# A change to a kernel

A Trainium2 kernel in raw Bass. Each change is traced through the code before it is run; then its result is given, and at the end why.

## The inputs

From the reference program:

~~~python
kernel_name = 'mk_cond_seq_d4_seqx_r4_77bd22'
~~~

The reference program's inputs, by name, type and shape:

~~~text
x: float32 [32, 256, 288]
cond_1152: float32 [32, 288]
L0_cond_w_mod: float32 [288, 1728]
L0_cond_b_mod: float32 [1728]
L0_cond_w_qkv: float32 [288, 864]
L0_cond_b_qkv: float32 [864]
L0_cond_g_q: float32 [18]
L0_cond_g_k: float32 [18]
L0_cond_w_proj: float32 [288, 288]
L0_cond_b_proj: float32 [288]
L0_cond_w1: float32 [288, 1152]
L0_cond_b1: float32 [1152]
L0_cond_w2: float32 [1152, 288]
L0_cond_b2: float32 [288]
L1_cond_qkv_w: float32 [288, 864]
L1_cond_qkv_b: float32 [864]
L1_cond_out_w: float32 [288, 288]
L1_cond_out_b: float32 [288]
L1_cond_w1: float32 [288, 1152]
L1_cond_b1: float32 [1152]
L1_cond_w2: float32 [1152, 288]
L1_cond_b2: float32 [288]
L1_cond_ada_w: float32 [288, 1728]
L1_cond_ada_b: float32 [1728]
L2_cond_w_qkv: float32 [288, 864]
L2_cond_b_qkv: float32 [864]
L2_cond_w_proj: float32 [288, 288]
L2_cond_b_proj: float32 [288]
L2_cond_qn_g: float32 [18]
L2_cond_qn_b: float32 [18]
L2_cond_kn_g: float32 [18]
L2_cond_kn_b: float32 [18]
L2_cond_w1: float32 [288, 1152]
L2_cond_b1: float32 [1152]
L2_cond_w2: float32 [1152, 288]
L2_cond_b2: float32 [288]
L2_cond_w_ada: float32 [288, 1728]
L2_cond_b_ada: float32 [1728]
L3_cond_P: float32 [288, 64]
L3_cond_W: float32 [2016, 288]
L3_cond_b: float32 [2016]
~~~

## The kernel

This version passes the check below. Parts that the changes do not touch are left out, as marked.

~~~python
from contextlib import ExitStack
import numpy as np
import concourse.bass as bass
from concourse import mybir
F32 = mybir.dt.float32
F32R = mybir.dt.float32r
I32 = mybir.dt.int32
ALU = mybir.AluOpType
ACT = mybir.ActivationFunctionType
AX = mybir.AxisListType
B, T, D = 32, 256, 288
H, HD = 16, 18
F = 4 * D
LAYERS = 3
P = 128
NT = T // P
# ... lines 17 to 31 stand in the diff
    r_e=16, r_T=2, r_x=2, r_z=1, r_zs=1, r_y=1, r_ys=1, r_o=2, r_x3=2,
)
def upto(name, run, k):
    return run * PER_RUN[name] + k
def build(nc, t):
    with ExitStack() as ctx:
        def sb(name, shape, dt=F32, at=ctx):
            return at.enter_context(nc.sbuf_tensor(name, shape, dt))
        def ps(name, shape):
            return ctx.enter_context(nc.psum_tensor(name, shape, F32))
        def sem(name):
            return ctx.enter_context(nc.semaphore(name))
        s = {name: sem(name) for name in PER_RUN}
        def wait(eng, name, run, k):
            value = upto(name, run, k)
            if not (isinstance(value, int) and value <= 0):
                eng.wait_ge(s[name], value)
        S = ps("S", [P, 4, 512])
        ABANK = [ps("A0", [P, 512]), ps("A1", [P, 512])]
        MBANK = [ps("M0", [P, 512]), ps("M1", [P, 512])]
        ident = sb("ident", [P, P])
# ... lines 53 to 60 left out
        wqkv = [sb(f"wqkv_{h}", [KP, KC, 3 * D], F32R) for h in ("hi", "lo")]
        wo = [sb(f"wo_{h}", [KP, KC, D], F32R) for h in ("hi", "lo")]
        w1 = [sb(f"w1_{h}", [KP, KC, F], F32R) for h in ("hi", "lo")]
        w2 = [sb(f"w2_{h}", [P, FM, D], F32R) for h in ("hi", "lo")]
        bqkv = sb("bqkv", [P, 3 * D])
        gam = sb("gam", [P, 2 * HD])
        bet = sb("bet", [P, 2 * HD])
# ... lines 68 to 75 left out
        amod = sb("amod", [KP, 6])
        oraw = sb("oraw", [P, 4, T])
# ... lines 78 to 90 stand in the diff
        on = flat[:, 4 * NT * D:5 * NT * D].rearrange("p (t d) -> p t d", t=NT)
# ... lines 92 to 98 stand in the diff
        veA = sb("veA", [P, NT])
        sm = sb("sm", [P, 64])
        nv = sb("nv", [P, 64])
        na = sb("na", [P, 64])
        ny = sb("ny", [P, 64])
# ... lines 104 to 134 left out
        set_done = sem("set_done")
# ... lines 136 to 149 left out
        V_RING = 2
# ... lines 151 to 154 left out
        def load_m(sp, layer, cs):
            for c in cs:
                ap, rows, cols, _ = m_chunks(layer)[c]
                if c >= V_RING:
                    sp.wait_ge(v_lo, layer * NCH + c - V_RING + 1)
                to = vst[c % V_RING][0:rows, 0:cols]
                if len(ap.shape) == 3:
                    to = to.rearrange("p (k n) -> p k n", k=ap.shape[1])
# ... lines 163 to 169 left out
        def high_m(act, layer, cs):
            for c in cs:
                _, rows, cols, to = m_chunks(layer)[c]
                act.wait_ge(v_in[c % V_RING], 16 * (layer * NCH // V_RING + c // V_RING + 1))
                act.activation(to[0], vst[c % V_RING][0:rows, 0:cols], ACT.Identity).then_inc(v_hi, 1)
        def low_m(pool, layer, cs):
            for c in cs:
                _, rows, cols, to = m_chunks(layer)[c]
# ... lines 178 to 185 left out
        def center(dve, columns, rows):
            by_head = columns.rearrange("p (h d) -> p h d", d=HD)
# ... lines 188 to 204 left out
        for layer in range(LAYERS):
# ... lines 206 to 209 left out
            rot = layer == LAYERS - 1
            eps = QK_EPS[layer]
            early = (0,) if eps is None else (0, 1)
            w = t[layer]
            def qk_run(n):
# ... lines 215 to 221 stand in the diff
                slot(None, None, first)
                slot(first, None, first + 1)
                slot(first + 1, first, first + 2)
                with eng.Fori(start, last - 1) as n:
# ... lines 226 to 235 left out
            with ExitStack() as lc:
                block = lc.enter_context(nc.Block())
                @block.sync
                def _(sp):
# ... lines 240 to 278 left out
                    for to, ap in parameter_loads:
                        sp.dma_start(to, ap).then_inc(p_in, 16)
                    load_m(sp, layer, range(V_RING))
                    slots(sp, slot)
                    sp.wait_ge(s["m_out"], upto("m_out", last, 0))
# ... lines 284 to 295 stand in the diff
                    def M_mod(n):
                        wait(pool, "m_xf", n, 0)
                        pool.tensor_copy(mmod[:, :], modT[:, layer, 6:12, bass.ds(n - first, 1)].rearrange("p c b -> p (c b)")).then_inc(s["m_mod"], 1)
                    def A_rstd(n):
# ... lines 300 to 302 left out
                        pool.tensor_scalar(veA[:, :], mvA[:, :, 1], 1.0, 1e-6, ALU.mult, ALU.add).then_inc(s["a_ve"], 1)
# ... lines 304 to 378 left out
                def _(act):
# ... lines 380 to 390 left out
                    def M_gelu(n, f):
                        wait(act, "m_h", n, f + 1)
                        if f == 0:
                            wait(act, "m_xl", n, 1)
                        if f >= 2:
                            wait(act, "m_hl", n, f - 1)
                        for i in range(min(2, FM - 2 * f)):
                            op = act.activation(hf[:, f % 2, i * T:(i + 1) * T], MBANK[f % 2][:, i * T:(i + 1) * T],
                                                ACT.Gelu if rot else ACT.Gelu_apprx_tanh, bias=b1T[:, 2 * f + i:2 * f + i + 1])
                        op.then_inc(s["m_hf"], 1)
# ... lines 401 to 442 stand in the diff
                        wait(act, "a_nT", n, 2)
                        act.activation(oh[:, 2, :], ABANK[1][0:KP, 0:T], ACT.Identity).then_inc(s["a_oh"], 1)
                    def R_x(n):
                        b = n - first
                        wait(act, "r_T", b, 1)
                        act.activation(xf2[:, 0:2, :].rearrange("p m c -> p (m c)"), MBANK[1][0:KP, :], ACT.Identity).then_inc(s["r_x"], 1)
                        wait(act, "r_T", b, 2)
                        act.activation(xf2[:, 2, :], MBANK[0][0:KP, 0:T], ACT.Identity).then_inc(s["r_x"], 1)
                    def R_z(n):
                        wait(act, "r_z", n - first, 1)
                        act.activation(zT[:, :], MBANK[1][0:ROT, 0:T], ACT.Identity).then_inc(s["r_zs"], 1)
                    def R_y(n):
                        wait(act, "r_y", n - first, 1)
                        act.activation(yT[:, :], MBANK[0][0:ROT, 0:T], ACT.Identity).then_inc(s["r_ys"], 1)
                    def slot(a, m, p):
# ... lines 458 to 464 left out
                            M_xf(m)
# ... lines 466 to 497 stand in the diff
                        elif rot and m is not None:
                            R_x(m)
                            R_z(m)
                            R_y(m)
                        if a is not None and m is None:
                            high_m(act, layer, (NCH - 1,))
                        if a is not None:
                            load_table(a, 1, ACT.Gelu if rot else ACT.Gelu_apprx_tanh)
                            A_ohi(a)
                    slots(act, slot)
# ... lines 508 to 514 stand in the diff
                    def own(op):
                        op.then_inc(dve_step, 1)
                        state["k"] += 1
                        dve.wait_ge(dve_step, state["from"] + state["k"])
# ... lines 519 to 555 left out
                    def A_xf(n, c):
# ... lines 557 to 561 left out
                        dve.tensor_scalar(xf[:, c, :], MBANK[1][0:KP, (c % 2) * T:(c % 2 + 1) * T], amod[:, 3 + c:4 + c],
                                          amod[:, c:c + 1], ALU.mult, ALU.add).then_inc(s["a_xf"], 1)
                    def A_xl(n):
                        wait(dve, "a_qkv", n, 0)
                        wait(dve, "a_xh", n, 1)
                        dve.tensor_tensor(xl[:, :, :], xf, xh[:, :, :].bitcast(F32), ALU.subtract).then_inc(s["a_xl"], 1)
                    def M_xl(n):
                        wait(dve, "m_h", n, 0)
                        wait(dve, "m_xh", n, 3)
                        dve.tensor_tensor(xl2[:, :, :], xf2, xh2[:, :, :].bitcast(F32), ALU.subtract).then_inc(s["m_xl"], 1)
# ... lines 572 to 583 stand in the diff
                    def A_heads_sum(n):
                        wait(dve, "a_sq", qk_run(n), 1)
                        own(dve.tensor_reduce(nv[:, :], sq.rearrange("p (g d) -> p g d", d=HD), AX.X, ALU.add))
                    def A_heads_rstd(n):
                        own(dve.tensor_scalar(nv[:, :], nv[:, :], 1.0 / HD, eps, ALU.mult, ALU.add))
                        own(dve.tensor_scalar(ny[:, :].bitcast(I32), nv[:, :].bitcast(I32), 1, None, ALU.logical_shift_right))
                        own(dve.tensor_scalar(ny[:, :].bitcast(I32), ny[:, :].bitcast(I32), -1.0, float(NEWTON_MAGIC), ALU.mult, ALU.add))
                        for _ in range(3):
                            own(dve.scalar_tensor_tensor(out=na[:, :], in0=ny[:, :], scalar=-0.5, in1=ny[:, :], op0=ALU.mult, op1=ALU.mult))
# ... lines 593 to 633 stand in the diff
                        dve.tensor_tensor(hl[:, 2 * f:2 * f + m, :].rearrange("p m c -> p (m c)"), hf[:, f % 2, 0:m * T],
                                          hh[:, 2 * f:2 * f + m, :].rearrange("p m c -> p (m c)").bitcast(F32),
                                          ALU.subtract).then_inc(s["m_hl"], 1)
                    def A_max(n, p):
                        wait(dve, "a_S", n, p + 1)
                        if p == 0:
                            wait(dve, "a_nm", n, 0)
                        r = 2 * (p % 2)
# ... lines 642 to 656 stand in the diff
                        wait(dve, "a_pv", n, 2 * i + 2)
                        dve.tensor_copy(oraw[:, 2 * i:2 * i + 2, :].rearrange("p m c -> p (m c)"), ABANK[i][:, :]).then_inc(s["a_o"], 1)
                    def A_out(n):
                        for i in range(NT):
                            wait(dve, "a_oT", n, i + 1)
# ... lines 662 to 672 left out
                        dve.tensor_tensor(ol[:, 2, :], ABANK[1][0:KP, 0:T], oh[:, 2, :].bitcast(F32), ALU.subtract).then_inc(s["a_ol"], 1)
# ... lines 674 to 699 left out
                    def slot(a, m, p):
# ... lines 701 to 710 left out
                        if m is not None:
# ... lines 712 to 718 stand in the diff
                                dve.wait_ge(v_lo, NCH * (layer + 1))
                            M_norm(m)
                        if a is not None:
                            A_qkv(a, (3, 4))
                            if eps is not None:
                                A_heads_sum(a)
# ... lines 725 to 732 stand in the diff
                            wait(dve, "a_pr", last, 0)
                            low_a(dve, layer + 1)
                        if m is not None:
# ... lines 736 to 743 stand in the diff
                                M_hl(m, f)
# ... lines 745 to 764 stand in the diff
                            low_a(dve, layer)
                        if m is not None and rot:
# ... lines 767 to 796 left out
                def _(pe):
# ... lines 798 to 810 left out
                    def A_turn(n, m, part):
                        if part == 0:
                            wait(pe, "a_xn", n, 2)
                            if m is not None:
                                wait(pe, "m_x2", m, 1)
                        else:
                            wait(pe, "a_xf", n, 2)
                        for c in ((0, 1), (2,))[part]:
                            for i in range(NT):
                                op = pe.transpose(MBANK[1][0:KP, (c % 2) * T + i * P:(c % 2) * T + (i + 1) * P],
                                                  xn[:, i, c * KP:(c + 1) * KP], ident[:, :])
                        op.then_inc(s["a_xT"], 1)
                    def A_qkv(n, fills):
                        if fills[0] == 0:
                            wait(pe, "a_xl", n, 1)
                        for f in fills:
                            i, part = (f // 2, f % 2) if f < 4 else (f - 4, 2)
                            if f == 0:
                                wait(pe, "a_ex", n, -1)
                            elif f == 2:
                                wait(pe, "a_ex", n, 0)
                            elif f >= 4:
                                wait(pe, "a_qkvd", n, f - 3)
# ... lines 834 to 908 stand in the diff
                            if i == 0:
                                wait(pe, "a_o", n, 2)
                            for j in range(4):
                                op = pe.transpose(ABANK[i][:, j * P:(j + 1) * P], oraw[:, j, i * P:(i + 1) * P], ident[:, :])
                            op.then_inc(s["a_oT"], 1)
                    def A_turn_n(n):
                        wait(pe, "a_on", n, 2)
# ... lines 916 to 974 left out
                    def R_turn(n, p=None):
                        wait(pe, "m_x2", n, 2)
                        if p is not None:
                            wait(pe, "a_xf", p, 3)
                        turn3(xo, MBANK[::-1], "r_T", n)
                    def R_z(n):
                        wait(pe, "r_x", n - first, 2)
                        for k in range(KC):
                            op = pe.matmul(MBANK[1][0:ROT, 0:T], U[:, k, :], xf2[:, k, :], start=(k == 0), stop=(k == KC - 1))
                        op.then_inc(s["r_z"], 1)
                    def R_y(n):
                        wait(pe, "r_zs", n - first, 1)
                        wait(pe, "r_e", n - first, 16)
                        constant_wait(pe)
                        pe.matmul(MBANK[0][0:ROT, 0:T], eb[:, :], zT[:, :], start=True, stop=True).then_inc(s["r_y"], 1)
# ... lines 990 to 993 left out
                    def slot(a, m, p):
                        def down(i, lo, hi):
                            if m is not None and hi > lo:
                                M_down(m, i, lo, hi)
# ... lines 998 to 1024 left out
                        if eps is not None:
                            here = 18 if rot else 12
                            down(0, 0, here)
                            fills = [lambda f=f: down(0, here + (27 - here) * f // 5, here + (27 - here) * (f + 1) // 5) for f in range(5)]
                            if rot:
                                down(1, 0, 9)
                        elif m is not None:
                            fills = [lambda f=f: M_up(m, f) for f in range(2, 5)] + [lambda: down(0, 0, 12), lambda: down(0, 12, 27)]
# ... lines 1033 to 1092 stand in the diff
    HB = B // 2
    with ExitStack() as ctx:
        def sb(name, shape, dt=F32):
            return ctx.enter_context(nc.sbuf_tensor(name, shape, dt))
# ... lines 1097 to 1102 left out
        WJ = 16
# ... lines 1104 to 1115 left out
        after = sb("after", [P, ROT])
# ... lines 1117 to 1183 left out
        def _(pool):
            made = [0]
            def own(op):
                op.then_inc(const, 1)
                made[0] += 1
                pool.wait_ge(const, made[0])
            def keep(tile, rows, op, value, step=1, tilestep=-1):
                view = tile[rows[0]:rows[1], :]
                own(pool.affine_select(out=view, in_=view, compare_op=op, fill=value, base=0,
                                       pattern=[[tilestep, view.shape[1]]], channel_multiplier=step))
# ... lines 1194 to 1245 left out
        def _(dve):
# ... lines 1247 to 1249 left out
            def basis_step(j):
                count = [0]
                def own(op):
                    op.then_inc(g_step, 1)
                    count[0] += 1
                    dve.wait_ge(g_step, j * GS + count[0])
# ... lines 1256 to 1293 left out
            for c in range(NJ):
# ... lines 1295 to 1297 left out
                for h in range(2):
                    to = Bm[h * ROT:(h + 1) * ROT, :, c * WJ:(c + 1) * WJ]
# ... lines 1300 to 1442 left out
    at = np.zeros((ROT, ROT), np.int64)
    at[iu, ju] = at[ju, iu] = np.arange(iu.size)
# ... lines 1445 to 1451 left out
~~~

## The check

Each version is built for the chip and then run in the instruction-level simulator with its race detector on. The run must end, and the outputs must be finite and agree with the reference within bounds. A version can fail by a data race, a semaphore race, a deadlock, NaN or inf, wrong values, a read of memory that it has not written, or a refusal by the build. The simulator fills memory that was never written with NaN and refuses most reads of bytes that still belong to an earlier tile.

## Change 1, to the kernel above

~~~diff
--- before.py
+++ after.py
@@ -17,15 +17,16 @@
 KC, KP = 3, 96
 FM = F // P
 PAIRS = H // 2
-SLOT = 64
+SLOT = 32
+QUADS = H // 4
 ROT = 64
 SQUARINGS, TAYLOR = 9, 6
 NEWTON_MAGIC = 0x5F3759DF
 QK_EPS = (1e-6, None, 1e-5)
 PER_RUN = dict(
     a_x=16, a_g=16, a_st=1, a_ve=1, a_rs=1, a_xn=2, a_xT=2, a_xf=3, a_xh=1, a_xl=1, a_qkv=6, a_qkvd=6,
-    a_sq=1, a_nrm=1, a_qs=1, a_qh=1, a_kh=2, a_kl=1, a_T=8, a_qT=4, a_kT=4, a_S=16, a_mx=8,
-    a_nm=1, a_T2=4, a_q2a=2, a_q2d=2, a_ex=8, a_pv=4, a_o=2, a_oT=2, a_on=2, a_nT=2, a_oh=2, a_ol=2,
+    a_sq=1, a_nrm=1, a_T=4, a_qhi=2, a_khi=2, a_qlo=2, a_klo=2, a_S=12, a_mx=8,
+    a_nm=1, a_nmT=1, a_nmc=1, a_ex=8, a_pv=4, a_o=2, a_oT=2, a_on=2, a_nT=2, a_oh=2, a_ol=2,
     a_pr=2, a_prd=2, a_gb=1, a_xa=1, a_x1=2, a_warm=2,
     m_g=16, m_bn=2, m_st=1, m_ve=1, m_rs=1, m_xn=2, m_gb=1, m_xb=1, m_xT=2, m_xf=3, m_xh=3, m_xl=1, m_h=5,
     m_hf=5, m_hh=5, m_hl=5, m_y=2, m_x2=2, m_out=16, m_mod=1, a_mod=1,
@@ -78,13 +79,17 @@
         xf = oraw[0:KP, 0:3, :]
         xh = sb("xh", [KP, KC, T], F32R)
         xl = sb("xl", [KP, KC, T], F32R)
-        qs = sb("qs", [P, NT, H, SLOT], F32R)
-        ks = sb("ks", [P, NT, H, SLOT], F32R)
+        qs = sb("qs", [P, NT, H, SLOT])
+        ks = sb("ks", [P, NT, H, SLOT])
         V = sb("V", [P, NT, H, 32])
-        qT = sb("qT", [P, PAIRS, T], F32R)
-        oh, ol = (qT[0:KP, KC * i:KC * i + KC, :] for i in range(2))
-        kT = sb("kT", [P, PAIRS, T], F32R)
-        pT = sb("pT", [P, 4, 2, 512])
+        qT = sb("qT", [P, 2, QUADS, T], F32R)
+        kT = sb("kT", [P, 2, QUADS, T], F32R)
+        oh, ol = (qT[0:KP, i, 0:KC, :] for i in range(2))
+        nm4 = sb("nm4", [P, NT, 4, SLOT])
+        nmT = sb("nmT", [P, T], F32R)
+        pickf = sb("pickf", [P, QUADS, P])
+        pick = sb("pick", [P, QUADS, P], F32R)
+        pT = sb("pT", [P, 2, 4, 512])
         flat = pT[:, :, :, :].rearrange("p s a c -> p (s a c)")
         qk = flat[:, 0:NT * 2 * D].rearrange("p (t c) -> p t c", t=NT)
         sq = flat[:, NT * 2 * D:2 * NT * 2 * D]
@@ -92,7 +97,6 @@
         arrive = ([flat[0:KP, 3 * D * k:3 * D * (k + 1)] for k in range(KC)]
                   + [flat[0:KP, 9 * D:10 * D], xa[0:KP, 0, :], xa[0:KP, 1, :]])
         mx = sb("mx", [P, PAIRS, 2, NT])
-        nmx = sb("nmx", [P, PAIRS, 2, NT])
         stA = sb("stA", [P, NT, 6])
         mvA = sb("mvA", [P, NT, 2])
         rsA = sb("rsA", [P, NT])
@@ -215,7 +219,7 @@
                 return n - B if layer == 2 else n
             def wait_normed(eng, n):
                 if eps is None:
-                    wait(eng, "a_qkvd", n, 6)
+                    wait(eng, "a_qkvd", n, 4)
                 else:
                     wait(eng, "a_nrm", qk_run(n), 1)
             def slots(eng, slot):
@@ -284,12 +288,19 @@
                 @block.gpsimd
                 def _(pool):
                     def constants():
-                        pool.memset(qs[:, :, :, :].bitcast(F32), 0.0).then_inc(set_done, 1)
-                        pool.memset(ks[:, :, :, :].bitcast(F32), 0.0).then_inc(set_done, 1)
+                        pool.memset(qs[:, :, :, :], 0.0).then_inc(set_done, 1)
+                        pool.memset(ks[:, :, :, :], 0.0).then_inc(set_done, 1)
                         pool.memset(V[:, :, :, :], 0.0).then_inc(set_done, 1)
-                        pool.wait_ge(set_done, 3)
-                        pool.memset(ks[:, :, :, 0:2].bitcast(F32), 1.0).then_inc(set_done, 1)
+                        pool.memset(nm4[:, :, :, :], 0.0).then_inc(set_done, 1)
+                        pool.memset(pickf[:, :, :], 0.0).then_inc(set_done, 1)
+                        pool.wait_ge(set_done, 5)
                         pool.memset(V[:, :, :, 0:1], 1.0).then_inc(set_done, 1)
+                        for r in range(4):
+                            pool.wait_ge(set_done, 6 + r)
+                            pool.affine_select(out=pickf[:, :, :], in_=pickf[:, :, :], compare_op=ALU.not_equal, fill=1.0, base=-(SLOT + 1) * r,
+                                               pattern=[[-4, QUADS], [0, P]], channel_multiplier=1).then_inc(set_done, 1)
+                        pool.wait_ge(set_done, 10)
+                        pool.tensor_scalar(pick[:, :, :], pickf[:, :, :], 1.0, 0.0, ALU.mult, ALU.add).then_inc(set_done, 1)
                     def A_mod(n, layer, first):
                         wait(pool, "a_xf", n, 0)
                         pool.tensor_copy(amod[:, :], modT[:, layer, 0:6, bass.ds(n - first, 1)].rearrange("p c b -> p (c b)")).then_inc(s["a_mod"], 1)
@@ -401,42 +412,25 @@
                     def A_square(n):
                         wait(act, "a_qkvd", n, 4)
                         act.activation(sq, qk.rearrange("p t c -> p (t c)"), ACT.Square).then_inc(s["a_sq"], 1)
-                    def A_hi(n):
-                        wait(act, "a_T", n, 0)
-                        wait_normed(act, n)
-                        for i in range(NT):
-                            kv = qk[:, i, D:2 * D].rearrange("p (h d) -> p h d", h=H)
-                            op = act.activation(ks[:, i, :, 2:2 + HD], kv, ACT.Identity)
-                        op.then_inc(s["a_kh"], 1)
-                        wait(act, "a_T2", n, 0)
-                        for i in range(NT):
-                            qv = qk[:, i, 0:D].rearrange("p (h d) -> p h d", h=H)
-                            op = act.activation(qs[:, i, :, 2 + HD:2 + 2 * HD], qv, ACT.Identity)
-                        op.then_inc(s["a_qh"], 1)
-                        for i in range(NT):
-                            kv = qk[:, i, D:2 * D].rearrange("p (h d) -> p h d", h=H)
-                            op = act.activation(ks[:, i, :, 2 + 2 * HD:2 + 3 * HD], kv, ACT.Identity)
-                        op.then_inc(s["a_kh"], 1)
-                    def A_turned(n, f):
+                    def A_hi(n, f):
                         if f == 0:
                             wait(act, "a_S", n, 0)
                             wait(act, "a_pr", n, 0)
                         wait(act, "a_T", n, 2 * f + 1)
-                        act.activation(qT[:, 2 * f:2 * f + 2, :].rearrange("p m c -> p (m c)"), ABANK[0][:, :], ACT.Identity).then_inc(s["a_qT"], 1)
+                        act.activation(qT[:, 0, 2 * f:2 * f + 2, :].rearrange("p m c -> p (m c)"), ABANK[0][:, :], ACT.Identity).then_inc(s["a_qhi"], 1)
                         wait(act, "a_T", n, 2 * f + 2)
-                        act.activation(kT[:, 2 * f:2 * f + 2, :].rearrange("p m c -> p (m c)"), ABANK[1][:, :], ACT.Identity).then_inc(s["a_kT"], 1)
-                    def A_turned2(n, f):
-                        wait(act, "a_T2", n, f + 1)
-                        act.activation(qT[:, 2 * f:2 * f + 2, :].rearrange("p m c -> p (m c)"), ABANK[f % 2][:, :], ACT.Identity).then_inc(s["a_q2a"], 1)
+                        act.activation(kT[:, 0, 2 * f:2 * f + 2, :].rearrange("p m c -> p (m c)"), ABANK[1][:, :], ACT.Identity).then_inc(s["a_khi"], 1)
+                    def A_shift(n):
+                        wait(act, "a_nmT", n, 1)
+                        act.activation(nmT[:, :], ABANK[0][:, 0:T], ACT.Identity).then_inc(s["a_nmc"], 1)
                     def load_table(n, i, function):
                         wait(act, "a_warm", n, i)
                         act.activation(warm[:, i:i + 1], mhalf[:, 0:1], function).then_inc(s["a_warm"], 1)
-                    def A_exp(n, p):
-                        if p >= 4:
-                            wait(act, "a_pv", n, p // 2 - 1)
-                        wait(act, "a_S", n, PAIRS + p + 1)
-                        r = 2 * (p % 2)
-                        act.activation(pT[:, p % 4, :, :], S[:, r:r + 2, :], ACT.Exp, scale=float(HD) ** -0.5).then_inc(s["a_ex"], 1)
+                    def A_exp(n, g, h):
+                        if g >= 2:
+                            wait(act, "a_pv", n, g - 1)
+                        wait(act, "a_S", n, PAIRS + g + 1)
+                        act.activation(pT[:, g % 2, 2 * h:2 * h + 2, :], S[:, 2 * h:2 * h + 2, :], ACT.Exp, scale=float(HD) ** -0.5).then_inc(s["a_ex"], 1)
                     def A_ohi(n):
                         wait(act, "a_nT", n, 1)
                         act.activation(oh[:, 0:2, :].rearrange("p m c -> p (m c)"), ABANK[0][0:KP, :], ACT.Identity).then_inc(s["a_oh"], 1)
@@ -466,32 +460,26 @@
                         if a is None and m is not None and layer < LAYERS - 1:
                             wait(act, "a_pr", last, 0)
                             high_a(act, layer + 1)
-                        if a is not None and eps is None:
-                            A_hi(a)
                         late = a is not None and eps is None
                         if m is not None:
-                            for f in range(2 if late else 5 if rot else 4):
+                            for f in range(2 if late else 5):
                                 M_gelu(m, f)
-                        if a is not None and eps is not None:
-                            A_hi(a)
-                        if m is not None and not late and not rot:
-                            M_gelu(m, 4)
                         if a is not None:
-                            for f in range(4):
-                                if m is not None and late and f in (1, 3):
-                                    M_gelu(m, 2 + f // 2)
-                                A_turned(a, f)
+                            A_hi(a, 0)
                             if m is not None and late:
+                                M_gelu(m, 2)
+                            A_hi(a, 1)
+                            if m is not None and late:
+                                M_gelu(m, 3)
                                 M_gelu(m, 4)
                             load_table(a, 0, ACT.Exp)
-                            A_turned2(a, 0)
-                            A_turned2(a, 2)
-                            for i in range(PAIRS):
-                                A_exp(a, i)
+                            A_shift(a)
+                            for i in range(2 * QUADS):
+                                A_exp(a, i // 2, i % 2)
                                 if m is not None and rot:
-                                    if i == 4:
+                                    if i == 3:
                                         R_x(m)
-                                    if i == 6:
+                                    if i == 5:
                                         R_z(m)
                                     if i == 7:
                                         R_y(m)
@@ -508,7 +496,7 @@
                 @block.vector
                 def _(dve):
                     STEPS_P = 1
-                    STEPS_A = 4 + (14 if eps is not None else 0) + (1 if rot else 0)
+                    STEPS_A = 1 + (14 if eps is not None else 0) + (1 if rot else 0)
                     STEPS_M = 2
                     base = steps[0]
                     state = {}
@@ -572,12 +560,16 @@
                     def A_qkv(n, fills):
                         if fills[0] == 0:
                             wait(dve, "a_pv", n, 0)
+                            if eps is None:
+                                wait(dve, "a_T", n, 0)
                         for f in fills:
                             wait(dve, "a_qkv", n, f + 1)
                             i, part = (f // 2, f % 2) if f < 4 else (f - 4, 2)
-                            to = qk[:, i, part * D:(part + 1) * D] if part < 2 else V[:, i, :, 1:1 + HD]
                             a, b = S[:, f % 4, 0:D], bqkv[:, part * D:(part + 1) * D]
-                            if part == 2:
+                            if part < 2 and eps is not None:
+                                to = qk[:, i, part * D:(part + 1) * D]
+                            else:
+                                to = (qs[:, i, :, 0:HD], ks[:, i, :, 0:HD], V[:, i, :, 1:1 + HD])[part]
                                 a, b = (z.rearrange("p (h d) -> p h d", h=H) for z in (a, b))
                             dve.tensor_tensor(to, a, b, ALU.add).then_inc(s["a_qkvd"], 1)
                     heads = qk.rearrange("p t c -> p (t c)").rearrange("p (g d) -> p g d", d=HD)
@@ -593,41 +585,36 @@
                             own(dve.tensor_tensor(na[:, :], na[:, :], nv[:, :], ALU.mult))
                             own(dve.scalar_tensor_tensor(out=ny[:, :], in0=na[:, :], scalar=1.5, in1=ny[:, :], op0=ALU.add, op1=ALU.mult))
                     def A_heads_norm(n, m):
-                        own(dve.tensor_tensor(heads, heads, ny[:, :].unsqueeze(2).broadcast_to([P, 64, HD]), ALU.mult))
+                        wait(dve, "a_T", n, 0)
+                        by_head = qk.rearrange("p t (x h d) -> p t x h d", x=2, d=HD)
+                        scale = ny[:, :].rearrange("p (t x h) -> p t x h", t=NT, x=2)
+                        for x in range(2):
+                            for j in range(NT):
+                                to = ks[:, j, :, 0:HD] if x and not rot else by_head[:, j, x]
+                                op = dve.tensor_tensor(to, by_head[:, j, x], scale[:, j, x].unsqueeze(2).broadcast_to([P, H, HD]), ALU.mult)
+                        own(op)
                         if m is not None:
                             M_hl(m, 1)
-                        for table, op in ((gam, ALU.mult),) + (((bet, ALU.add),) if rot else ()):
-                            parts = 2 if rot else 1
+                        if rot:
                             for j in range(NT):
-                                part = qk[:, j, 0:parts * D].rearrange("p (x h d) -> p x h d", h=H, d=HD)
-                                step = dve.tensor_tensor(part, part, table[:, 0:parts * HD].rearrange("p (x d) -> p x d", d=HD)
-                                                         .unsqueeze(2).broadcast_to([P, parts, H, HD]), op)
-                            if table is (bet if rot else gam):
-                                step.then_inc(s["a_nrm"], 1)
-                                wait(dve, "a_nrm", qk_run(n), 1)
-                            else:
-                                own(step)
-                                if m is not None:
-                                    M_hl(m, 2)
-                    def A_halves(n):
-                        wait(dve, "a_T2", n, 0)
-                        wait(dve, "a_qkvd", n, 6)
-                        dve.memset(qs[:, :, :, 0:2].bitcast(F32), 0.0)
-                        for i in range(NT):
-                            qv = qk[:, i, 0:D].rearrange("p (h d) -> p h d", h=H)
-                            op = dve.tensor_copy(qs[:, i, :, 2:2 + HD], qv)
-                        own(op)
-                        for i in range(NT):
-                            qv = qk[:, i, 0:D].rearrange("p (h d) -> p h d", h=H)
-                            op = dve.tensor_tensor(qs[:, i, :, 2 + 2 * HD:2 + 3 * HD], qv, qs[:, i, :, 2:2 + HD].bitcast(F32), ALU.subtract)
-                        op.then_inc(s["a_qs"], 1)
-                        wait(dve, "a_kh", n, 1)
-                        wait(dve, "a_T", n, 0)
-                        for i in range(NT):
-                            op = dve.tensor_tensor(
-                                ks[:, i, :, 2 + HD:2 + 2 * HD], qk[:, i, D:2 * D].rearrange("p (h d) -> p h d", h=H),
-                                ks[:, i, :, 2:2 + HD].bitcast(F32), ALU.subtract)
-                        op.then_inc(s["a_kl"], 1)
+                                part = qk[:, j, 0:2 * D].rearrange("p (x h d) -> p x h d", h=H, d=HD)
+                                step = dve.tensor_tensor(part, part, gam[:, :].rearrange("p (x d) -> p x d", d=HD)
+                                                         .unsqueeze(2).broadcast_to([P, 2, H, HD]), ALU.mult)
+                            own(step)
+                            if m is not None:
+                                M_hl(m, 2)
+                        for x, slots_of in ((0, qs), (1, ks))[0:2 if rot else 1]:
+                            for j in range(NT):
+                                step = dve.tensor_tensor(slots_of[:, j, :, 0:HD], by_head[:, j, x],
+                                                         (bet if rot else gam)[:, x * HD:(x + 1) * HD].unsqueeze(1).broadcast_to([P, H, HD]),
+                                                         ALU.add if rot else ALU.mult)
+                        step.then_inc(s["a_nrm"], 1)
+                    def A_lo(n, f):
+                        for x, (bank, done, hi) in enumerate(((ABANK[0], "a_qlo", "a_qhi"), (ABANK[1], "a_klo", "a_khi"))):
+                            wait(dve, hi, n, f + 1)
+                            t = (qT, kT)[x]
+                            dve.tensor_tensor(t[:, 1, 2 * f:2 * f + 2, :].rearrange("p m c -> p (m c)"), bank[:, :],
+                                              t[:, 0, 2 * f:2 * f + 2, :].rearrange("p m c -> p (m c)").bitcast(F32), ALU.subtract).then_inc(s[done], 1)
                     def M_hl(n, f):
                         wait(dve, "m_hh", n, f + 1)
                         m = min(2, FM - 2 * f)
@@ -642,15 +629,10 @@
                         dve.tensor_reduce(mx[:, p, :, :], S[:, r:r + 2, :].rearrange("p a (t k) -> p a t k", t=NT),
                                           AX.X, ALU.max).then_inc(s["a_mx"], 1)
                     def A_negmax(n):
-                        wait(dve, "a_T", n, 8)
+                        wait(dve, "a_nmT", n, 0)
                         wait(dve, "a_mx", n, PAIRS)
-                        own(dve.tensor_scalar(nmx[:, :, :, :], mx[:, :, :, :], -1.0, None, ALU.mult))
-                        view = nmx[:, :, :, :].rearrange("p q a t -> p t (q a)")
-                        own(dve.tensor_copy(qs[:, :, :, 0], view))
-                        dve.tensor_tensor(qs[:, :, :, 1], view, qs[:, :, :, 0].bitcast(F32), ALU.subtract).then_inc(s["a_nm"], 1)
-                    def A_turned2(n, f):
-                        wait(dve, "a_T2", n, f + 1)
-                        dve.tensor_copy(qT[:, 2 * f:2 * f + 2, :].rearrange("p m c -> p (m c)"), ABANK[f % 2][:, :]).then_inc(s["a_q2d"], 1)
+                        dve.tensor_scalar(nm4[:, :, :, 0:H], mx[:, :, :, :].rearrange("p q a t -> p t (q a)").unsqueeze(2).broadcast_to([P, NT, 4, H]),
+                                          -1.0, None, ALU.mult).then_inc(s["a_nm"], 1)
                     def A_oraw(n, p, i):
                         if i == 0 and p is not None:
                             wait(dve, "a_xl", p, 1)
@@ -712,7 +694,7 @@
                             M_stats(m)
                         if a is not None:
                             if m is None and layer == 0:
-                                dve.wait_ge(set_done, 5)
+                                dve.wait_ge(set_done, 11)
                             A_qkv(a, (1, 2) if eps is None else (2,))
                         if m is not None:
                             if isinstance(m, int) and m == first:
@@ -725,8 +707,6 @@
                             A_qkv(a, (5,))
                         if m is not None:
                             M_xl(m)
-                        if a is not None and eps is None:
-                            A_halves(a)
                         if a is not None and eps is not None:
                             A_heads_rstd(a)
                         if a is None and m is not None and layer < LAYERS - 1:
@@ -736,8 +716,8 @@
                             M_hl(m, 0)
                         if a is not None and eps is not None:
                             A_heads_norm(a, m)
-                        if a is not None and eps is not None:
-                            A_halves(a)
+                        if a is not None:
+                            A_lo(a, 0)
                         if m is not None:
                             for f in range(1 if a is None or eps is None else 3 if rot else 2,
                                            5 if a is None or eps is not None else 2):
@@ -745,20 +725,18 @@
                         if a is not None:
                             for i in range(PAIRS):
                                 A_max(a, i)
-                                if m is not None and eps is None and i in (0, 2, 4):
+                                if i == 1:
+                                    A_lo(a, 1)
+                                if m is not None and eps is None and i in (1, 3, 5):
                                     M_hl(m, 2 + i // 2)
                             A_negmax(a)
                         if m is not None:
                             M_x2(m, 0)
-                        if a is not None:
-                            A_turned2(a, 1)
                         if p is not None and (a is not None or layer == 0):
                             A_stats(p)
                         if a is None and m is not None and layer < LAYERS - 1:
                             A_stats(last)
                             A_norm(last)
-                        if a is not None:
-                            A_turned2(a, 3)
                         if p is not None and (a is not None or layer == 0):
                             A_norm(p)
                         if a is None and m is None and layer == 0:
@@ -834,75 +812,69 @@
                             three(S[:, f % 4, 0:D], (xh, xl), wqkv, KC,
                                   lambda x, k: x[:, k, i * P:(i + 1) * P],
                                   lambda wt, k: wt[:, k, part * D:(part + 1) * D]).then_inc(s["a_qkv"], 1)
-                    def A_turn_pairs(bank, x, f):
-                        for p in range(2):
+                    def A_turn_quads(bank, x, f):
+                        for q in range(2):
                             for i in range(NT):
-                                op = pe.transpose(bank[:, p * T + i * P:p * T + (i + 1) * P],
-                                                  x[:, i, 4 * f + 2 * p:4 * f + 2 * p + 2, :].rearrange("p h d -> p (h d)").bitcast(F32), ident[:, :])
+                                op = pe.transpose(bank[:, q * T + i * P:q * T + (i + 1) * P],
+                                                  x[:, i, 8 * f + 4 * q:8 * f + 4 * q + 4, :].rearrange("p h d -> p (h d)"), ident[:, :])
                         return op
                     def A_turn_q(n, f):
                         if f == 0:
                             wait(pe, "a_prd", n, 0)
-                            wait(pe, "a_qh", n, 1)
-                            wait(pe, "a_qs", n, 1)
+                            wait_normed(pe, n)
                         else:
-                            wait(pe, "a_qT", n, f)
-                        A_turn_pairs(ABANK[0], qs, f).then_inc(s["a_T"], 1)
+                            wait(pe, "a_qhi", n, f)
+                            wait(pe, "a_qlo", n, f)
+                        A_turn_quads(ABANK[0], qs, f).then_inc(s["a_T"], 1)
                     def A_turn_k(n, f):
-                        if f == 0:
-                            wait(pe, "a_kh", n, 2)
-                            wait(pe, "a_kl", n, 1)
-                        else:
-                            wait(pe, "a_kT", n, f)
-                        A_turn_pairs(ABANK[1], ks, f).then_inc(s["a_T"], 1)
+                        if f:
+                            wait(pe, "a_khi", n, f)
+                            wait(pe, "a_klo", n, f)
+                        A_turn_quads(ABANK[1], ks, f).then_inc(s["a_T"], 1)
                     def A_scores(n, p):
-                        if p % 2 == 0:
-                            wait(pe, "a_qT", n, p // 2 + 1)
-                            wait(pe, "a_kT", n, p // 2 + 1)
+                        if p % 4 == 0:
+                            wait(pe, "a_qhi", n, p // 4 + 1)
+                            wait(pe, "a_khi", n, p // 4 + 1)
                         if p < 2:
                             wait(pe, "a_qkvd", n, 6)
                         else:
                             wait(pe, "a_mx", n, p - 1)
                         for i in range(NT):
                             for a in range(2):
-                                rows = slice(a * SLOT, (a + 1) * SLOT)
-                                op = pe.matmul(S[:, 2 * (p % 2) + a, i * T:(i + 1) * T], qT[rows, p, i * P:(i + 1) * P], kT[rows, p, :],
+                                r = 2 * (p % 2) + a
+                                rows = slice(SLOT * r, SLOT * (r + 1))
+                                op = pe.matmul(S[:, r, i * T:(i + 1) * T], qT[rows, 0, p // 2, i * P:(i + 1) * P], kT[rows, 0, p // 2, :],
                                                start=True, stop=True)
                         op.then_inc(s["a_S"], 1)
-                    def A_turn_q2(n, f):
-                        if f == 0:
-                            wait(pe, "a_qT", n, 4)
-                            wait(pe, "a_nm", n, 1)
-                        if f == 1:
-                            wait(pe, "a_kT", n, 4)
-                        if f == 2:
-                            wait(pe, "a_q2a", n, 1)
-                        if f == 3:
-                            wait(pe, "a_q2d", n, 1)
-                        A_turn_pairs(ABANK[f % 2], qs, f).then_inc(s["a_T2"], 1)
-                    def A_scoresT(n, p):
-                        if p % 2 == 0:
-                            wait(pe, "a_q2a" if p % 4 == 0 else "a_q2d", n, p // 4 + 1)
-                        if p < 2:
-                            wait(pe, "a_mx", n, PAIRS - 1 + p)
+                    def A_turn_max(n):
+                        wait(pe, "a_qlo", n, 2)
+                        wait(pe, "a_nm", n, 1)
+                        for t in range(NT):
+                            op = pe.transpose(ABANK[0][:, t * P:(t + 1) * P], nm4[:, t, :, :].rearrange("p r h -> p (r h)"), ident[:, :])
+                        op.then_inc(s["a_nmT"], 1)
+                    def A_scoresT(n, g):
+                        if g == 0:
+                            wait(pe, "a_nmc", n, 1)
+                            wait(pe, "a_klo", n, 2)
+                            wait(pe, "a_mx", n, PAIRS)
                         else:
-                            wait(pe, "a_ex", n, p - 1)
+                            wait(pe, "a_ex", n, 2 * g)
                         for i in range(NT):
-                            for a in range(2):
-                                rows = slice(a * SLOT, (a + 1) * SLOT)
-                                op = pe.matmul(S[:, 2 * (p % 2) + a, i * T:(i + 1) * T], kT[rows, p, i * P:(i + 1) * P], qT[rows, p, :],
-                                               start=True, stop=True)
+                            at = slice(i * P, (i + 1) * P)
+                            for j in range(4):
+                                for a in range(4):
+                                    rows = slice(SLOT * a, SLOT * (a + 1))
+                                    keys = (kT[rows, 0, g, at], kT[rows, 0, g, at], kT[rows, 1, g, at], pick[rows, g, :])[j]
+                                    queries = (qT[rows, 0, g, :], qT[rows, 1, g, :], qT[rows, 0, g, :], nmT[rows, :])[j]
+                                    op = pe.matmul(S[:, a, i * T:(i + 1) * T], keys, queries, start=(j == 0), stop=(j == 3))
                         op.then_inc(s["a_S"], 1)
-                    def A_pv(n, j):
-                        if j == 0:
-                            wait(pe, "a_q2a", n, 2)
-                            wait(pe, "a_q2d", n, 2)
-                        wait(pe, "a_ex", n, 2 * j + 2)
+                    def A_pv(n, g):
+                        wait(pe, "a_ex", n, 2 * g + 2)
                         for i in range(NT):
-                            for g in range(4):
-                                op = pe.matmul(ABANK[j // 2][32 * g:32 * g + 32, (j % 2) * T:(j % 2 + 1) * T], V[:, i, 4 * j + g, :],
-                                               pT[:, (2 * j + g // 2) % 4, g % 2, i * T:(i + 1) * T], start=(i == 0), stop=(i == NT - 1),
-                                               tile_position=(0, 32 * g))
+                            for a in range(4):
+                                op = pe.matmul(ABANK[g // 2][32 * a:32 * a + 32, (g % 2) * T:(g % 2 + 1) * T], V[:, i, 4 * g + a, :],
+                                               pT[:, g % 2, a, i * T:(i + 1) * T], start=(i == 0), stop=(i == NT - 1),
+                                               tile_position=(0, 32 * a))
                         op.then_inc(s["a_pv"], 1)
                     def A_turn_o(n):
                         for i in range(NT):
@@ -1033,60 +1005,54 @@
                         else:
                             fills = [lambda: None] * 5
                         if m is None and layer == 0:
-                            pe.wait_ge(set_done, 5)
+                            pe.wait_ge(set_done, 11)
                         A_turn_q(a, 0)
                         A_turn_k(a, 0)
-                        if eps is None:
-                            fills[0]()
+                        fills[0]()
+                        A_scores(a, 0)
+                        A_scores(a, 1)
                         A_turn_q(a, 1)
-                        if eps is not None:
-                            fills[0]()
                         A_turn_k(a, 1)
-                        for f in range(4):
+                        fills[1]()
+                        for f in range(1, 4):
                             A_scores(a, 2 * f)
                             A_scores(a, 2 * f + 1)
-                            if f < 2:
-                                A_turn_q(a, f + 2)
-                                A_turn_k(a, f + 2)
                             fills[f + 1]()
-                        places = ((9, 12, 16, 16, 21, 24, 27), (0, 3, 7, 7, 12, 15, 27), (17, 20, 24, 27, 27, 27, 27))[layer]
+                        places = ((4, 7, 12, 16, 19, 21, 24, 27), (3, 6, 11, 15, 18, 20, 24, 27), (13, 16, 21, 25, 27, 27, 27, 27))[layer]
                         down(1, 9 if rot else 0, places[0])
-                        A_turn_q2(a, 0)
-                        A_turn_q2(a, 1)
+                        A_turn_max(a)
                         down(1, places[0], places[1])
-                        A_turn_q2(a, 2)
-                        A_turn_q2(a, 3)
                         A_scoresT(a, 0)
+                        down(1, places[1], places[2])
                         A_scoresT(a, 1)
-                        down(1, places[1], places[2])
-                        for j in range(1, 4):
-                            A_scoresT(a, 2 * j)
-                            A_scoresT(a, 2 * j + 1)
-                            A_pv(a, j - 1)
-                            if j == 1:
-                                down(1, places[2], places[3])
-                                if p is not None:
-                                    A_turn(p, m, 0)
-                            if p is not None and j == 2:
-                                A_turn(p, m, 1)
-                            if m is not None and rot:
-                                if j == 2:
-                                    R_turn(m, p)
-                                if j == 3:
-                                    R_z(m)
-                                    R_y(m)
+                        A_pv(a, 0)
+                        if p is not None:
+                            A_turn(p, m, 0)
+                        down(1, places[2], places[3])
+                        A_scoresT(a, 2)
+                        A_pv(a, 1)
+                        if p is not None:
+                            A_turn(p, m, 1)
+                        if m is not None and rot:
+                            R_turn(m, p)
+                        down(1, places[3], places[4])
+                        A_scoresT(a, 3)
+                        A_pv(a, 2)
+                        if m is not None and rot:
+                            R_z(m)
+                            R_y(m)
+                        down(1, places[4], places[5])
                         A_pv(a, 3)
-                        down(1, places[3], places[4])
                         if rot and m is not None:
                             R_out(m)
                         A_turn_o(a)
                         if p is not None:
                             A_qkv(p, (0,))
-                        down(1, places[4], places[5])
+                        down(1, places[5], places[6])
                         A_turn_n(a)
                         if p is not None and eps is not None:
                             A_qkv(p, (1,))
-                        down(1, places[5], places[6])
+                        down(1, places[6], places[7])
                         A_proj(a)
                     slots(pe, slot)
 def preamble(nc, t, sem, S, ABANK, MBANK, ident, modT, U, UT, mhalf, gates, expm):
~~~

### Trace

1. Hunks, in order.
- Header: SLOT 64 to 32, QUADS=4; PER_RUN gets a_T=4, a_qhi/a_khi/a_qlo/a_klo=2, a_S=12, a_nmT, a_nmc.
- Buffers: qs, ks become fp32 with 32 columns per head; qT, kT become [P, 2, QUADS, T]; oh, ol alias qT; nm4, nmT, pickf, pick are new; pT is [P,2,4,512]; nmx is gone.
- wait_normed: a_qkvd count 6 to 4.
- Pool constants: set_done ends at 11.
- ACT: A_hi(n, f), A_shift, A_exp(n, g, h).
- ACT slot: the order of M_gelu around A_hi changes.
- DVE: STEPS_A, A_qkv, A_heads_norm, A_lo, A_negmax.
- DVE slot: A_halves is removed, A_lo(a, 0) and A_lo(a, 1) are added, and M_hl places move.
- PE: quad turns, row tiles of 32, A_turn_max, A_scoresT of four products, A_pv.
- PE slot: reordered fills and places.

2. Is set_done consistent? Five memsets give 5, and the V column gives 6. The selects wait 6, 7, 8, 9 and reach 10; pick waits 10 and gives 11. DVE and PE both use `wait_ge(set_done, 11)`. It closes.

3. Does pick choose the right row? The select puts 1 where partition - 4g - 33r = 0, which is partition 32r + (4g + r). nm4 after its transpose has head h at partition 32r + h, in all four quadrants. Head 4g + r is the head of quad g, row tile r. For g=3, r=3 the offset is 15, inside the quadrant. A_scores p uses r = 2*(p%2)+a and quad p//2, so the head is 2p + a, matching mx's (q a) order. It holds.

4. Do row tiles share a PSUM bank? A_scores writes bank r from rows 32r; A_scoresT writes bank a from rows 32a. Each row tile keeps its own bank. The Trainium skill's TensorE page names starts 0/32/64/96 for row tiles, so row 96 is a legal position. Whether the builder infers 96 without `tile_position` is not shown in the printed lines.

5. Are S banks reused safely? PE `wait(pe, "a_ex", n, 2 * g)` holds A_scoresT g until both exps of g-1. A_qkv f=0 waits a_ex n,-1, seven exps of the last run; the seventh is g=3, h=0, which read banks 0 and 1. f=2 waits for the eighth, which read banks 2 and 3. Consistent.

6. Is pT reused safely? A_exp g=2 waits a_pv 1, which is pv 0, the last reader of slot 0; g=3 waits a_pv 2. Slot 1 covers flat 2048 to 4095, and `on` is 2304 to 2879. DVE writes `on` only after a_oT, which follows a_o 2, which follows a_pv 4. Closed.

7. Is the qT alias safe? A_hi f=0 waits `a_S, n, 0` and `a_pr, n, 0`, so the earlier scores and the projection of oh and ol are finished. A_lo waits a_qhi, which follows those waits on ACT. For the writes of `A_hi` and `A_lo` it is closed by those two waits.

8. Does STEPS_A match the own calls? A_heads_sum 1, A_heads_rstd 3 + 9 = 12, A_heads_norm 1: 14, plus 1 for gam under rot. Old A_halves had 1 own and old A_negmax 2; both are gone, and 4 becomes 1. It agrees.

9. Can ACT and DVE wait on each other around A_lo in the unnormed layer 1 (eps None, so late)? ACT order: gelu 0, gelu 1, A_hi 0, gelu 2, A_hi 1, gelu 3, gelu 4. DVE order: M_hl 0, A_lo 0, M_hl 1, A_max 0, A_max 1, A_lo 1, M_hl 2. gelu 2 needs m_hl 1, which M_hl 0 gives. A_hi 1 needs turn q1, which needs A_lo 0. gelu 3 needs m_hl 2, given by M_hl 1; gelu 4 needs m_hl 3, given by M_hl 2, which follows A_lo 1, which needs only A_hi 1. Each wait points to something earlier. Layer 1 moves.

10. The same question for layer 0: QK_EPS[0] = 1e-6, rot False, late False. Take a slot with a and m both present, which `slot(first + 1, first, first + 2)` gives first.
ACT now runs `for f in range(2 if late else 5): M_gelu(m, f)`, so gelu 0 to 4 all come before `A_hi(a, 0)`. The old code ran four there, then A_hi, then gelu 4.
M_gelu has `if f >= 2: wait(act, "m_hl", n, f - 1)`. For f=2 it needs 1, for f=3 it needs 2, for f=4 it needs 3 of this run.

11. Who gives m_hl 3 in layer 0? The only printed increment is M_hl, one per call. DVE order in the slot: `M_hl(m, 0)` makes 1. `A_heads_norm(a, m)` calls `M_hl(m, 1)`, making 2; its `M_hl(m, 2)` sits under `if rot:` and does not run. Next comes `A_lo(a, 0)`. Only after that does the loop run with start `3 if rot else 2`, that is f = 2, 3, 4. So the third increment comes from the M_hl after A_lo.

12. What does A_lo(a, 0) wait for? `wait(dve, hi, n, f + 1)` with hi = "a_qhi", f = 0: the first a_qhi increment of this run. That comes from the activation in `A_hi(a, 0)`, which ACT issues after gelu 4. ACT stands at gelu 4 on m_hl 3, DVE stands at A_lo on a_qhi 1. Each engine's waits are met in its program order, so neither can pass the other.
Could an unprinted line give the missing increment? M_hl 2 is called by the printed loop for this layer, and a second call would push the per-run count past `m_hl=5`. The run offsets do not help: m's run has exactly two increments so far, and runs before it supply only 5 each.

13. Does the last layer share it? There rot is True, so A_heads_norm issues M_hl 1 and M_hl 2 before A_lo; m_hl reaches 3 and gelu 4 proceeds. The fault is confined to layer 0, but layer 0 runs first.

14. Remaining places, briefly. A_turn_max writes ABANK[0] after a_qlo 2, so A_lo's last read of that bank is over, and a_qlo follows a_qhi. A_pv 0 overwrites ABANK[0] after a_ex 2, which follows A_shift on ACT in order. A_pv 2 writes ABANK[1] long after `a_klo, n, 2`, waited on in A_scoresT 0. nm4 is rewritten after `a_nmT, n, 0`. No fault there.

15. Weighing: the cycle gelu 4 → m_hl 3 → A_lo 0 → a_qhi 1 → gelu 4 is certain on every schedule, in the first slot of layer 0 that has both a and m. The inferred tile position at row 96 is the one place where a build refusal could come earlier, and nothing printed supports it. The forecast is a hang.

Verdict before the run: it deadlocks (chance of passing: 4 in 100).

### Result

The version deadlocked.

~~~text
DeadlockException: Deadlock detected!
simulate(): machine quiescent with 13 timeline(s) still parked — deadlock:
  Core 0: ACT waits for DVE, DVE waits for ACT.
  The program has branches, so an instruction said to be still to come may never run.
  Core 0: ACT is stuck at I-3347 (Activation, kernel.py:409): m_hl (Sem153) is 2 and must be >= 3. DVE I-3872 (TensorTensor, kernel.py:621) would add 1, but comes 2 instructions after I-3868, where DVE is stuck; 57 more instructions would add to it.
  Core 0: DVE is stuck at I-3868 (TensorTensor, kernel.py:616): a_qhi (Sem115) is 2 and must be >= 3. ACT I-3351 (Activation, kernel.py:420) would add 1, but comes 2 instructions after I-3347, where ACT is stuck; 21 more instructions would add to it.
  Core 0:
~~~

## Trying a fix

Steps 10 to 12 found it: `m_hl` 2 of 3 is run 0 of m, gelu 4; `a_qhi` 2 of 3 is run 1 of a, `A_lo(a, 0)`. The cut message adds nothing. `M_hl(m, 2)` must precede `A_lo` in layer 0, as `rot` already has it.

~~~diff
--- before.py
+++ after.py
@@ -602,6 +602,6 @@
                                                          .unsqueeze(2).broadcast_to([P, 2, H, HD]), ALU.mult)
                             own(step)
-                            if m is not None:
-                                M_hl(m, 2)
+                        if m is not None:
+                            M_hl(m, 2)
                         for x, slots_of in ((0, qs), (1, ks))[0:2 if rot else 1]:
                             for j in range(NT):
@@ -720,5 +720,5 @@
                             A_lo(a, 0)
                         if m is not None:
-                            for f in range(1 if a is None or eps is None else 3 if rot else 2,
+                            for f in range(1 if a is None or eps is None else 3,
                                            5 if a is None or eps is not None else 2):
                                 M_hl(m, f)
~~~

The third `m_hl` now comes before DVE waits for `a_qhi`, so gelu 4 and then `A_hi(a, 0)` can issue. Each run still makes five `m_hl` increments, and no `own` count moves. `M_hl(m, 2)` needs only gelu 2 and its high half, which likely rest on no turn of a. The order matches the last layer. What remains is a later race or deadlock that this stop hid, in code the run never reached. Chance of passing: 66 in 100.

The patched version deadlocked.

~~~text
DeadlockException: Deadlock detected!
simulate(): machine quiescent with 13 timeline(s) still parked — deadlock:
  Core 0: DVE waits for PE, PE waits for DVE.
  The program has branches, so an instruction said to be still to come may never run.
  Core 0: DVE is stuck at I-11287 (TensorTensor, kernel.py:674): m_y (Sem154) is 129 and must be >= 130. PE I-12645 (Matmult, kernel.py:943) would add 1, but comes 10 instructions after I-12634, where PE is stuck; 6 more instructions would add to it.
  Core 0: PE is stuck at I-12634 (Matmult, kernel.py:798): a_xf (Sem107) is 198 and must be >= 200. DVE I-11293 (TensorScalarPtr, kernel.py:550) would add 1, but comes 3 instructions after I-11287, where DVE is stuck; 5 more instructions would add to it.
  Core 0: SP is stuck at I-10212 (DMACopy, kernel.py:262): r_x3 (Sem167) is 0 and must be >= 2. DVE I-11308 (TensorTensor, kernel.py:681) woul
~~~

### A second try, on top of the first

The first fault is gone: its cycle no longer shows, and the counts have reached layer 2, where another stands. `m_y` 130 is 64*2 + 2: the second half of run 64. `a_xf` 200 is 66*3 + 2: part 1 of `A_turn(p, m, 1)` for run 66. DVE holds at 674, likely `M_x2(m, 1)`, ahead of its `a_xf` increments. PE holds in that turn, ahead of the last `down`. The new third row of `places` sets `places[3]` to 25, so two of the 27 steps of `down(1, ...)` come after the turn; the old row reached 27 before it. `R_turn`, which waits `m_x2` 2, has the same need. So `places[3]` must be 27. The SP line, cut short, waits on DVE's later `r_x3`.

~~~diff
--- before.py
+++ after.py
@@ -1019,5 +1019,5 @@
                             A_scores(a, 2 * f + 1)
                             fills[f + 1]()
-                        places = ((4, 7, 12, 16, 19, 21, 24, 27), (3, 6, 11, 15, 18, 20, 24, 27), (13, 16, 21, 25, 27, 27, 27, 27))[layer]
+                        places = ((4, 7, 12, 16, 19, 21, 24, 27), (3, 6, 11, 15, 18, 20, 24, 27), (13, 16, 21, 27, 27, 27, 27, 27))[layer]
                         down(1, 9 if rot else 0, places[0])
                         A_turn_max(a)
~~~

All 27 steps of `down(1, ...)` now precede `A_turn(p, m, 1)` and `R_turn`, so `m_y` reaches 2, DVE passes to its `a_xf` increments, and PE follows. The later `down` calls of layer 2 become empty, which `hi > lo` allows. After that, `R_x`, `R_z` and `R_y` at exps 3, 5 and 7 wait only on PE work already issued. The risk is a race or wrong values in the tail of layer 2, which no run has reached. Chance of passing: 74 in 100.

The patched version passed the check.

The pass confirms the two edits together; the second had no run alone, and the patched version was not run on a chip. It cures both cycles. It gives up `M_hl` 2 behind `A_lo(a, 0)` in layer 0 and the last `down(1, ...)` steps behind `R_turn`. "must precede" is too strong: gelu 4 behind `A_hi(a, 0)` would serve by the printed lines (not run). "must be 27" holds only while either turn stands ahead of `down(1, places[3], places[4])`. "already issued" is false: `R_turn` follows `A_scoresT(a, 2)`; exp 3 needs only `A_scoresT(a, 1)`. Both tries rest partly on left-out lines: the bodies of `M_x2` and `M_down`, and what gives `m_hh`, are not printed.

## Why change 1 failed

The deciding rule, that each engine's stream is in order, comes from the PSUM page of the Trainium skill, which calls the ScalarE and VectorE queues strict FIFO and says that matmuls start and complete in program order. Before the change, in layer 0, ACT ran four gelus, then `A_hi`, then gelu 4, and `A_halves` waited on ACT only for `a_kh`. The second fault's rule: a turn must follow the `down` steps that DVE awaits before feeding it. A chip would hang too (not run).

The trace in hindsight. Steps 10 to 12 decided the first fault, and they hold. Step 13 is right that this cycle is confined to layer 0, but the last layer had a fault of its own. Step 1 lists the new `places`, and no later step counts them against `A_turn(p, m, 1)` and `R_turn`; the second run showed that gap.

The result settles the doubt of step 4 as far as the build goes: a program was built and simulated. Step 6 rests partly on left-out lines that write `on`, and the patched version raised nothing there.

To carry over. When a block that waits on another engine is placed ahead of increments that engine needs, count those increments per layer branch (`rot`, `eps`, each row of `places`) up to the new block and compare with the other engine's wait before its matching signal.
